# A change to a kernel

A Trainium2 kernel in raw Bass. Each change is traced through the code before it is run; then its result is given, and at the end why.

## The inputs

From the reference program:

~~~python
kernel_name = 'mk_xattn_ffn_d2_seqx_r8_369f1e'
~~~

The reference program's inputs, by name, type and shape:

~~~text
x: float32 [32, 64, 128]
ctx_1024: float32 [32, 64, 128]
mask_Bx1x1xS2_ff0: float32 [32, 1, 1, 64]
L0_xattn_w_q: float32 [128, 128]
L0_xattn_b_q: float32 [128]
L0_xattn_w_k: float32 [128, 128]
L0_xattn_b_k: float32 [128]
L0_xattn_w_v: float32 [128, 128]
L0_xattn_b_v: float32 [128]
L0_xattn_w_o: float32 [128, 128]
L0_xattn_b_o: float32 [128]
L0_ffn_shared_gate: float32 [128, 352]
L0_ffn_shared_up: float32 [128, 352]
L0_ffn_shared_down: float32 [352, 128]
L0_ffn_routed_gate: float32 [7, 128, 352]
L0_ffn_routed_up: float32 [7, 128, 352]
L0_ffn_routed_down: float32 [7, 352, 128]
L0_ffn_Wr: float32 [128, 7]
L0_ffn_routing_bias: float32 [7]
L1_xattn_tgt_bias: float32 [1, 1, 64, 64]
L1_xattn_src_wq: float32 [128, 128]
L1_xattn_src_bq: float32 [128]
L1_xattn_src_wk: float32 [128, 128]
L1_xattn_src_bk: float32 [128]
L1_xattn_src_wv: float32 [128, 128]
L1_xattn_src_bv: float32 [128]
L1_xattn_src_wo: float32 [128, 128]
L1_xattn_src_bo: float32 [128]
L1_xattn_tgt_wq: float32 [128, 128]
L1_xattn_tgt_bq: float32 [128]
L1_xattn_tgt_wk: float32 [128, 128]
L1_xattn_tgt_bk: float32 [128]
L1_xattn_tgt_wv: float32 [128, 128]
L1_xattn_tgt_bv: float32 [128]
L1_xattn_tgt_wo: float32 [128, 128]
L1_xattn_tgt_bo: float32 [128]
L1_xattn_lstm_w: float32 [384, 512]
L1_xattn_lstm_b: float32 [512]
L1_xattn_ffn_w1: float32 [128, 512]
L1_xattn_ffn_b1: float32 [512]
L1_xattn_ffn_w2: float32 [512, 128]
L1_xattn_ffn_b2: float32 [128]
L1_ffn_wg: float32 [128, 8]
L1_ffn_w1: float32 [8, 128, 512]
L1_ffn_b1: float32 [8, 512]
L1_ffn_w2: float32 [8, 512, 128]
L1_ffn_b2: float32 [8, 128]
~~~

## The kernel

This version passes the check below. Parts that the changes do not touch are left out, as marked.

~~~python
from contextlib import ExitStack
import concourse.bass as bass
import numpy as np
from concourse import mybir
F32 = mybir.dt.float32
U32 = mybir.dt.uint32
I32 = mybir.dt.int32
F32R = mybir.dt.float32r
ALU = mybir.AluOpType
ACT = mybir.ActivationFunctionType
AX = mybir.AxisListType
P = 128
D = 128
B, S = 32, 64
T = B * S
NT = T // P
H, DK = 16, 8
RG = 4
HR = H // RG
NC = H // 2
E0, HID = 8, 352
NR = E0 - 1
# ... lines 23 to 26 left out
LAST = {e: max(a for a, (x, _) in enumerate(CHUNKS) if x == e) for e in range(E0)}
# ... lines 28 to 32 left out
DR = D + 2
# ... lines 34 to 36 left out
GRP = T // 512
# ... lines 38 to 44 left out
ADDED_AT = [4 * hi + 7 for _, hi in GROUPS[:3]]
# ... lines 46 to 48 left out
N_COLS = C_B1 + E1 * NF
def wait(eng, sem, value):
    if isinstance(value, int) and value <= 0:
        return
    eng.wait_ge(sem, value)
# ... lines 54 to 78 left out
def known(v, *values):
    return isinstance(v, int) and v in values
def build(nc, io, out):
    with ExitStack() as ctx:
        def sb(name, shape, dt=F32):
            return ctx.enter_context(nc.sbuf_tensor(name, shape, dt))
        def psum(name, shape):
            return ctx.enter_context(nc.psum_tensor(name, shape, F32))
# ... lines 87 to 89 left out
        x_mid = nc.dram_tensor("x_mid", (T, D), F32, kind="Internal").ap()
        X = sb("X", [P, NT, D])
# ... lines 92 to 121 left out
        on = [sb(f"on{i}", [P, H, DK]) for i in range(2)]
        oT = [sb(f"oT{i}", [P, P]) for i in range(2)]
        xo = [sb(f"xo{i}", [P, D]) for i in range(2)]
        wat = sb("wat", [P, 12, D])
        wg = sb("wg", [P, E0, HID])
        wu = sb("wu", [P, E0, HID])
        wd = sb("wd", [P, E0, 3, D])
        lw = sb("lw", [P, 3, 4 * P])
        f1 = sb("f1", [P, 4 * P])
        f2 = sb("f2", [P, 4, D])
        wr = sb("wr", [P, 8])
        wg1 = sb("wg1", [P, E1])
        cols = sb("cols", [P, N_COLS])
        rows = sb("rows", [P, 2, D])
        rb = sb("rb", [P, NR])
        msk = sb("msk", [P, NT, S])
        tb = sb("tb", [P, S])
        ident = sb("ident", [P, P])
        sooner = sb("sooner", [P, P])
        same_b = sb("same_b", [P, P])
        hm = sb("hm", [P, HR])
        small = sb("small", [P, NR * NR + 2 * E1])
        before = small[:, 0:NR * NR]
        rev = small[:, NR * NR:NR * NR + E1]
        ebase = small[:, NR * NR + E1:]
# ... lines 147 to 154 left out
        token = sb("token", [P, NT])
# ... lines 156 to 168 left out
        b2r = sb("b2r", [P, E1, D])
# ... lines 170 to 173 left out
        w2s = sb("w2s", [P, E1, NF, D])
        hE = [sb(f"hE{i}", [P, NF, CAP]) for i in range(2)]
        lwo = hE[0][:, :, :].rearrange("p c t -> p (c t)")[:, 0:8 * P].rearrange("p (m g) -> p m g", m=2)
        l_bias = sb("l_bias", [P, 4])
        yo = [sb(f"yo{i}", [P, 3, D]) for i in range(2)]
        SC = psum("SC", [P, RG, 512])
        PJ = psum("PJ", [P, 512])
# ... lines 181 to 187 stand in the diff
            proj_done q_ready kexp_ready scores_done biased_done max_done soft_done exp_done
            pt_done pt_copied pv_done recip_done norm_done ot_done ot_copied wo_done xo_ready resid_done
            v_copied fold_done fold_copied l_bias_ready kv_copied g_done g_copied xtm_copied bo_added b2_added x_mid_stored x_mid_loaded
            route_step sig_ready route_done
            gu_done silu_done h_done down_done acc_done
            gates_done o_gate_done tanh_done o_done ab_done c_done tc_done h_ready
            f_done relu_done f2_done f_added rows_transposed rows_evacuated last_evacuated rows_logits rows_copied token_kept
            gate_step gexp_ready onehot_ready count_done slots_ready scattered
            xin_transposed xin_copied e1_done e1_relu_a e1_relu_v e2_done y_biased y_ready
            out_stored""".split()
        s = {n: sem(n) for n in names}
# ... lines 199 to 221 stand in the diff
                sp.dma_start(wd[:, :, c, :], io["wd"][:, c * P:c * P + P, :].rearrange("e p d -> p e d")
                             ).then_inc(s["moe0_w_loaded"], 16)
            sp.dma_start(wd[0:96, :, 2, :], io["wd"][:, 256:352, :].rearrange("e p d -> p e d")
                         ).then_inc(s["moe0_w_loaded"], 16)
            with sp.Fori(1, NU0 // 2) as g:
                load0(2 * g, 0)
                load0(2 * g + 1, 1)
            for dst, src in ((lw[:, :, :], io["lw"]), (f1[:, :], io["f1"]),
# ... lines 230 to 232 left out
                sp.dma_start(dst, src).then_inc(s["late_w_loaded"], 16)
            sp.wait_ge(s["zero_ready"], 1)
            sp.dma_start(slots_in.rearrange("(p r) d -> p (r d)", p=P), zeros).then_inc(s["zero_stored"], 16)
            def ctx_again(i):
                wait(sp, s["proj_done"], NU0 + 2 * i - 1)
                ctx_tile(i, 0)
            def expert_weights(e):
                sp.dma_start(w1s[:, bass.ds(e, 1), :].rearrange("p a f -> p (a f)"),
                             io["e1w1"][bass.ds(e * P, P), :]).then_inc(s["expert_w_loaded"], 16)
                sp.dma_start(w2s[:, bass.ds(e, 1), :, :].rearrange("p a c d -> p (a c) d"),
                             io["e1w2"][bass.ds(e * DFF, DFF), :].rearrange("(c p) d -> p c d", p=P)
                             ).then_inc(s["expert_w_loaded"], 16)
            ctx_again(0)
            sp.wait_ge(s["gu_done"], GRP * NCH)
            for dst, src in ((b2r[:, :, :], "b2r"), (earlier[:, :], "earlier")):
                sp.dma_start(dst, io[src]).then_inc(s["b2r_loaded"], 16)
            sp.wait_ge(s["acc_done"], GRP * E0 + 2)
            sp.dma_start(x_mid.rearrange("(i p) d -> p i d", p=P), X[:, :, :]).then_inc(s["x_mid_stored"], 16)
            expert_weights(0)
            sp.wait_ge(s["x_mid_stored"], 16)
            sp.wait_ge(s["ln_xn"], 3 * GRP)
            x_steps = x_mid.rearrange("(b i l) d -> l b i d", b=B, l=4)
            for l in range(4):
                sp.dma_start(X[32 * l:32 * l + 32, :, :], x_steps[l]).then_inc(s["x_mid_loaded"], 16)
            with sp.Fori(1, E1) as e:
# ... lines 258 to 261 left out
            sp.wait_ge(s["f_added"], NT)
            out_steps = out.rearrange("(b i l) d -> l b i d", b=B, l=4)
            for l in range(4):
                sp.dma_start(out_steps[l], X[32 * l:32 * l + 32, :, :]).then_inc(s["out_stored"], 16)
            sp.wait_ge(s["scattered"], 16 * NT)
            for e in range(E1):
                rows_e = slots_in[e * CAP:(e + 1) * CAP, :]
                sp.dma_start(xin[e][:, 0:2, :], rows_e[0:256, :].rearrange("(c p) d -> p c d", p=P)
                             ).then_inc(xin_loaded[e], 16)
                sp.dma_start(xin[e][0:64, 2, :], rows_e[256:CAP, :]).then_inc(xin_loaded[e], 16)
            sp.wait_ge(s["out_stored"], 64)
            for u in range(2):
                sp.wait_ge(y_added[u], 48 * E1 // 2)
        @block.gpsimd
        def _(pool):
# ... lines 277 to 281 left out
            pool.memset(zeros, 0.0).then_inc(s["zero_ready"], 1)
            for u in range(4):
                link(pool.memset(vblk[u][:, :, :, :, :], 0.0))
            for u in range(4):
                for h in range(2):
                    link(pool.memset(vblk[u][64 * h:64 * h + 64, :, :, h, DK:DK + 1], 1.0))
# ... lines 288 to 294 stand in the diff
                scaled(cols[:, C_BQ[a]:C_BQ[a] + 1], QSCALE)
            link(pool.tensor_tensor(cols[:, C_BO1:C_BO1 + 1], cols[:, C_BO1:C_BO1 + 1], cols[:, C_BO2:C_BO2 + 1],
                                    ALU.add))
            scaled(cols[:, C_LB:C_LB + 1], 0.5)
# ... lines 299 to 311 stand in the diff
                    resid(2 * e + u, u)
                    src, hi, lo = w[:, bass.ds(e, 1), :].rearrange("p a k -> p (a k)"), *(
                        part[:, bass.ds(e * HID, HID)] for part in parts)
                    pool.tensor_copy(hi, src).then_inc(s["w_rounded"], 1)
                    pool.wait_ge(s["w_rounded"], 2 * e + u + 1)
                    pool.tensor_tensor(lo, src, hi, ALU.subtract).then_inc(s["w_split"], 1)
            pool.sem_inc(s["resid_done"], 2)
            steps(pool, NU0 // 2, resid2)
            for q in range(1, GRP):
                pool.wait_ge(s["ln_evacuated"], GRP + q + 1)
                pool.tensor_tensor(*(a[:, q * 512:q * 512 + 512] for a in (xP[1], xnT, xP[0])), ALU.subtract
                                   ).then_inc(s["x_split"], 1)
            pool.wait_ge(s["late_w_loaded"], 16 * N_LATE)
# ... lines 325 to 329 left out
            pool.wait_ge(s["ln_evacuated"], 2 * GRP + 1)
            def kv_copy(i):
                pool.wait_ge(s["proj_done"], NU0 + 2 * i)
                pool.tensor_copy(kvs[1][:, :], xnT[:, bass.ds(i * P, P)]).then_inc(s["kv_copied"], 1)
            def tile(i, more):
                if more:
                    kv_copy(i + 1)
                pool.tensor_copy(xtm.rearrange("p (t b) -> p b t", b=B)[:, bass.ds(2 * i, 2), :],
                                 xnT[:, bass.ds(i * P, P)].rearrange("p (b t) -> p b t", b=2)).then_inc(s["xtm_copied"], 1)
            kv_copy(0)
            pool.wait_ge(s["ln_evacuated"], 3 * GRP)
# ... lines 341 to 344 left out
            pool.tensor_copy(XN[:, :, D + 1:D + 2], token[:, :].unsqueeze(2)).then_inc(s["token_kept"], 1)
            pool.wait_ge(s["slots_ready"], 1)
            pool.wait_ge(s["zero_stored"], 16)
            pool.wait_ge(s["token_kept"], 1)
            for i in range(NT):
                pool.indirect_dma_start(slots_in, bass.IndirectOffsetOnAxis(ap=slot[:, i:i + 1], axis=0),
# ... lines 351 to 353 left out
            for e in range(E1):
                p = e % 2
                pool.wait_ge(s["y_ready"], e + 1)
                for c, (_, w) in enumerate(SL):
                    pool.indirect_dma_start(out, bass.IndirectOffsetOnAxis(ap=home[0:w, e, c:c + 1], axis=0),
                                            yo[p][0:w, c, :], None, bounds_check=T - 1, oob_is_err=False,
# ... lines 360 to 366 stand in the diff
                    last = pe.transpose(bank[:, t * P:t * P + P], xn[m % 2][:, t, :], ident[:, :])
                last.then_inc(s["ln_transposed"], 1)
            def route_logits(g):
                pe.wait_ge(s["ln_evacuated"], GRP + g + 1)
                for t in range(4):
                    o, i = 32 * g + 8 * t, 4 * g + t
                    last = pe.matmul(PJ[:, o:o + 8], xnT[:, i * P:i * P + P], wr[:, :], start=True, stop=True)
                last.then_inc(s["logits_done"], 1)
            def proj(a, n, i, p):
# ... lines 376 to 385 left out
                wait(pe, s["kexp_ready"], n)
                xt = xnT[:, bass.ds(i * P, P)]
                pe.matmul(PJ[:, 0:P], wat[:, 4 * a, :], xt, start=True, stop=True)
                pe.matmul(PJ[:, P:2 * P], wat[:, 4 * a + 1, :], kvs[p][:, :], start=True, stop=True)
                pe.matmul(PJ[:, 2 * P:3 * P], kvs[p][:, :], wat[:, 4 * a + 2, :], start=True, stop=True
                          ).then_inc(s["proj_done"], 1)
            def keep_warm(bank, n):
                for _ in range(n):
                    pe.matmul(bank, warm[:, 0:P], warm[:, :], start=True, stop=True)
            def scores(n, p, read_sem, read_count):
                pe.wait_ge(s["q_ready"], n + 1)
                pe.wait_ge(s["kexp_ready"], n + 1)
                wait(pe, s[read_sem], read_count)
# ... lines 399 to 403 left out
            def probs_t(n, p):
                wait(pe, s["pt_copied"], 2 * n)
                pe.wait_ge(s["exp_done"], n + 1)
                for h in range(2):
                    for c in range(4):
                        last = pe.transpose(PT[:, h, c * P:c * P + P], sc[p][:, 8 * h + 2 * c:8 * h + 2 * c + 2, :],
                                            ident[:, :])
                    last.then_inc(s["pt_done"], 1)
            def pv(n, p, v):
                pe.wait_ge(s["v_copied"], n + 1)
                for c in range(NC):
                    if c % 4 == 0:
                        pe.wait_ge(s["pt_copied"], 2 * n + 1 + c // 4)
                    for b in range(2):
                        last = pe.matmul(MI[S * b:S * b + S, 18 * c:18 * c + 18], PTs[p][:, c, S * b:S * b + S],
                                         vblk[v][:, c, b, :, :], start=True, stop=True)
                last.then_inc(s["pv_done"], 1)
# ... lines 421 to 432 stand in the diff
                pe.matmul(MI[:, P:2 * P], oT[p][:, :], wat[:, 3, :], start=True, stop=True).then_inc(s["wo_done"], 1)
            def step0(n, v):
                p = v % 2
                if not known(n, 0):
                    probs_t(n - 1, 1 - p)
                if not known(n, NU0 - 1):
                    scores(n + 1, 1 - p, "soft_done", n + 1)
                if not known(n, 0, 1):
                    pe.wait_ge(s["norm_done"], n - 1)
                    if not known(n, 2):
                        out0(n - 3, 1 - p)
# ... lines 444 to 456 stand in the diff
            pe.wait_ge(s["norm_done"], NU0 - 1)
            out0(NU0 - 3, 1)
            out_t(NU0 - 2, 0)
            pe.wait_ge(s["ot_copied"], NU0 - 1)
# ... lines 461 to 466 stand in the diff
            out_t(NU0 - 1, 1)
            route_logits(0)
            out0(NU0 - 1, 1)
            pe.wait_ge(s["moe0_w_loaded"], 16 * N_MOE)
            pe.wait_ge(s["x0_split"], 1)
            for q in range(GRP):
                wait(pe, s["x_split"], q)
# ... lines 474 to 479 left out
                def down(e):
                    pe.wait_ge(s["h_done"], q * NCH + LAST[e] + 1)
                    pe.wait_ge(s["acc_done"], q * E0 + e + 1)
                    for t in range(4):
                        for c, (_, w) in enumerate(CH):
# ... lines 485 to 488 left out
                for a, (e, c) in enumerate(CHUNKS):
# ... lines 490 to 497 left out
                    if q == 0 and a == 16:
                        pe.wait_ge(s["xo_ready"], NU0)
                        rows_turned(GRP + 1, MI)
                    elif q == 0 and a == 18:
                        pe.wait_ge(s["ln_evacuated"], GRP + 2)
                        rows_turned(GRP + 2, MI)
# ... lines 504 to 506 left out
                    elif q == 0 and a == 21:
                        pe.wait_ge(s["ln_evacuated"], GRP + 3)
                        rows_turned(GRP + 3, MI)
                    elif q == 1 and a == 0:
                        route_logits(2)
                        route_logits(3)
                    elif q and a == 16:
                        pe.wait_ge(s["ln_evacuated"], 2 * GRP + q - 1)
# ... lines 515 to 520 stand in the diff
            for g in range(4):
                last = pe.matmul(SC[:, 2, g:g + 1], lw[:, 1, g * P:g * P + P], cols[:, C_BO1:C_BO1 + 1],
                                 start=True, stop=True)
            last.then_inc(s["fold_done"], 1)
            def step1(m, v, i):
                n, p = NU0 + m, v % 2
                if not known(m, NU1 - 2, NU1 - 1):
                    proj(1 + p, n + 2, i + 1, p)
                if not known(m, 0, 1):
                    out_t(n - 2, p)
                if not known(m, 0):
                    probs_t(n - 1, 1 - p)
                if not known(m, NU1 - 1):
                    scores(n + 1, 1 - p, "biased_done", m + 1)
                if not known(m, 0):
                    pe.wait_ge(s["ot_copied"], n - 1)
                    pv(n - 1, 1 - p, (v - 1) % 4)
            pe.wait_ge(s["ln_evacuated"], 2 * GRP + 1)
# ... lines 539 to 544 left out
            pe.wait_ge(s["ln_evacuated"], 3 * GRP - 1)
            rows_turned(3 * GRP - 1, MI)
            pe.wait_ge(s["ln_evacuated"], 3 * GRP)
# ... lines 548 to 554 left out
            OG = [MI, PJ]
            def gate_in(k, g):
                m = BLK * k + g
                wait(pe, s["g_copied"], m if m > BLK else m - 1)
                dst = SC[:, 2 + g % 2 if k == 0 else 2, 0:P]
                pe.matmul(dst, lw[:, 0, g * P:g * P + P], xtm[:, k * P:k * P + P], start=True, stop=False)
                pe.matmul(dst, lwo[:, 0, g * P:g * P + P], otm[0][:, k * P:k * P + P], start=False, stop=False)
                pe.matmul(dst, lwo[:, 1, g * P:g * P + P], otm[1][:, k * P:k * P + P], start=False, stop=True
                          ).then_inc(s["g_done"], 1)
            def preload(kp, j, copied):
                u = j % 2
                pe.wait_ge(s["g_copied"], copied)
                pe.matmul(SC[:, u, 0:3 * B], ident[:, :], G[kp][:, j, 0:3, :], start=True, stop=False)
                pe.matmul(OG[u][:, 0:B], ident[:, :], G[kp][:, j, 3, :], start=True, stop=False)
# ... lines 569 to 576 left out
            def rows_t(a, lo, hi):
                pe.wait_ge(s["ln_xn"], 3 * GRP + a + 1)
                wait(pe, s["rows_copied"], a)
                for i in range(lo, hi):
                    bank = PT[:, 1, (i - lo) * P:(i - lo) * P + P] if i - lo < 4 else PJ[:, 0:P]
                    last = pe.transpose(bank, XN[:, i, 0:D], ident[:, :])
                last.then_inc(s["rows_transposed"], 1)
            def rows_logits(a, lo, hi, bank):
                pe.wait_ge(s["rows_evacuated"], a + 1)
                for i in range(lo, hi):
                    o = 8 * (i - GROUPS[a][0])
                    last = pe.matmul(bank[:, o:o + 8], xnT[:, i * P:i * P + P], wg1[:, :], start=True, stop=True)
                if hi == GROUPS[a][1]:
                    last.then_inc(s["rows_logits"], 1)
            def lstm_step(k, kp, j, more):
# ... lines 592 to 616 left out
                if k >= 2:
                    if j == 0:
                        wait(pe, s["f_added"], k - 2)
                    ffn_out(k - 2, j, PT[:, 0, 0:P])
                if k >= 1:
                    wait(pe, s["relu_done"], 4 * (k - 1) + j)
# ... lines 623 to 649 left out
            for c in range(4):
                ffn_out(NT - 1, c, MI[:, 0:P])
# ... lines 652 to 657 left out
            pe.matmul(PJ[:, 0:P], sooner[:, :], hot, start=True, stop=True)
            pe.matmul(MI[:, 0:P], same_b[:, :], hot, start=True, stop=True).then_inc(s["count_done"], 1)
            def expert_in(e, p):
                pe.wait_ge(xin_loaded[e], 32)
                wait(pe, s["xin_copied"], e - 1)
                for c, (o, w) in enumerate(SL):
                    last = pe.transpose(PT[:, p, o:o + w], xin[e][0:w, c, 0:D], ident[0:w, 0:w])
                last.then_inc(s["xin_transposed"], 1)
            def expert_mid(e, p):
                pe.wait_ge(s["xin_copied"], e + 1)
                for c in range(NF):
                    if c % 2 == 0:
                        wait(pe, s["e1_relu_a"], 2 * e - 1 + c // 2)
                    else:
                        wait(pe, s["e1_relu_v"], 2 * e - 1 + c // 2)
                    pe.matmul(SC[:, c, 0:CAP], w1s[:, e, c * P:c * P + P], xsT[p][:, :], start=True, stop=True
                              ).then_inc(s["e1_done"], 1)
            def expert_out(e, p):
                pe.wait_ge(s["e1_relu_a"], 2 * e + 2)
                pe.wait_ge(s["e1_relu_v"], 2 * e + 2)
                wait(pe, s["y_biased"], e - 1)
                for t, (o, w) in enumerate(SL):
                    for c in range(NF):
                        last = pe.matmul(TPB[p][0:w, t * P:t * P + P], hE[p][:, c, o:o + w], w2s[:, e, c, :],
# ... lines 682 to 689 left out
            with pe.Fori(0, 4) as _:
                keep_warm(SC[:, 3, :], BURST)
            pe.wait_ge(s["expert_w_loaded"], 2 * 16 * E1)
# ... lines 693 to 696 left out
        def _(act):
            act.wait_ge(s["prep_done"], 1)
            def rows_kept(m, bank):
                q = m % GRP
                act.wait_ge(s["ln_transposed"], m + 1)
                if GRP <= m < 2 * GRP:
                    act.activation(xP[0][:, q * 512:q * 512 + 512], bank[:, :], ACT.Copy)
                act.activation(xnT[:, q * 512:q * 512 + 512], bank[:, :], ACT.Copy).then_inc(s["ln_evacuated"], 1)
            def q_copy(a, n, p):
                act.wait_ge(s["proj_done"], n + 1)
                act.activation(qT[p][:, :], PJ[:, 0:P], ACT.Identity, bias=cols[:, C_BQ[a]:C_BQ[a] + 1],
                               scale=QSCALE).then_inc(s["q_ready"], 1)
            def v_copy(n, v):
                wait(act, s["pv_done"], n - 3)
                for b in range(2):
                    src = PJ[64 * b:64 * b + 64, 2 * P:3 * P].rearrange("p (c h d) -> p c h d", c=NC, h=2)
                    for h in range(2):
                        last = act.activation(vblk[v][64 * h:64 * h + 64, :, b, h, 0:DK], src[:, :, h, :], ACT.Copy)
# ... lines 715 to 723 left out
            def ot_copy(a, n, p):
                act.wait_ge(s["ot_done"], n + 1)
                act.activation(oT[p][:, :], MI[:, 0:P], ACT.Identity, bias=cols[:, C_BV[a]:C_BV[a] + 1]
                               ).then_inc(s["ot_copied"], 1)
            def otm_copy(n, u, i):
                act.wait_ge(s["ot_done"], n + 1)
# ... lines 730 to 737 stand in the diff
                act.activation(xo[p][:, :], MI[:, P:2 * P], ACT.Copy).then_inc(s["xo_ready"], 1)
            def step0(n, v):
                p = v % 2
                if not known(n, NU0 - 2, NU0 - 1):
                    q_copy(0, n + 2, p)
                    v_copy(n + 2, (v + 2) % 4)
                if not known(n, 0):
                    pt_copy(n - 1, 1 - p)
                if not known(n, 0, 1):
                    ot_copy(0, n - 2, p)
# ... lines 748 to 756 stand in the diff
            xo_copy(NU0 - 3, 1)
            rows_kept(GRP, PJ)
            ot_copy(0, NU0 - 1, 1)
            xo_copy(NU0 - 2, 0)
            xo_copy(NU0 - 1, 1)
# ... lines 762 to 764 left out
            for q in range(GRP):
                for a in range(NCH):
# ... lines 767 to 770 left out
                    elif q == 0 and a in (17, 19, 21):
                        rows_kept(GRP + (a - 15) // 2, MI)
                    elif q == 1 and a == 4:
                        route_exp(4, NT, ROUTE_STEPS + 2)
                    elif q and a == 17:
                        rows_kept(2 * GRP + q - 1, MI)
# ... lines 777 to 780 left out
            def step1(m, v, i):
                n, p = NU0 + m, v % 2
                if not known(m, 0, 1):
                    otm_copy(n - 2, p, i - 1)
                if not known(m, NU1 - 2, NU1 - 1):
                    q_copy(1 + p, n + 2, p)
                    v_copy(n + 2, (v + 2) % 4)
                if not known(m, 0):
# ... lines 789 to 793 left out
            rows_kept(3 * GRP - 1, MI)
# ... lines 795 to 802 left out
            def relu(i, c, bank):
                act.wait_ge(s["f_done"], 4 * i + c + 1)
                act.activation(F1T[i % 2][:, c, :], bank, ACT.Relu, bias=cols[:, C_F1 + c:C_F1 + c + 1]
                               ).then_inc(s["relu_done"], 1)
            def lstm_pair(g, more):
                for kp in range(2):
                    for j in range(BLK):
# ... lines 810 to 815 left out
                        act.activation(th[u][:, 3, :], [MI, PJ][u][:, 0:B], ACT.Tanh).then_inc(s["o_done"], 1)
# ... lines 817 to 839 left out
            def expert(e, p):
                wait(act, s["e2_done"], e - 1)
                for c in (0, 2):
                    act.wait_ge(s["e1_done"], NF * e + c + 1)
                    act.activation(hE[p][:, c, :], SC[:, c, 0:CAP], ACT.Relu,
                                   bias=cols[:, bass.ds(C_B1 + NF * e + c, 1)]).then_inc(s["e1_relu_a"], 1)
                if not (isinstance(e, int) and e == E1 - 1):
                    xin_copy(e + 1, 1 - p)
            def y_scale(e, p):
                act.wait_ge(s["y_biased"], e + 1)
                for c, (_, w) in enumerate(SL):
                    last = act.activation(yo[p][0:w, c, :], yo[p][0:w, c, :], ACT.Copy, scale=xin[e][0:w, c, D:D + 1])
# ... lines 852 to 859 left out
        def _(dve):
            dve.wait_ge(s["x_loaded"], 16)
# ... lines 862 to 866 left out
            def moments(a, b):
                link(dve.tensor_tensor(mean[:, a:b], st[:, a:b, 1], st[:, a:b, 4], ALU.add))
                link(dve.tensor_scalar(mean[:, a:b], mean[:, a:b], 0.5, None, ALU.mult))
                link(dve.tensor_tensor(nw[:, a:b], st[:, a:b, 1], st[:, a:b, 4], ALU.subtract))
                link(dve.scalar_tensor_tensor(nw[:, a:b], nw[:, a:b], 0.25, nw[:, a:b], ALU.mult, ALU.mult))
            def variance(a, b):
                link(dve.tensor_tensor(var[:, a:b], st[:, a:b, 2], st[:, a:b, 5], ALU.add))
                link(dve.scalar_tensor_tensor(var[:, a:b], var[:, a:b], 1.0 / D, nw[:, a:b], ALU.mult, ALU.add))
                link(dve.tensor_scalar(var[:, a:b], var[:, a:b], EPS, None, ALU.add))
            def first_guess(a, b):
                link(dve.tensor_scalar(guess[:, a:b], var[:, a:b].bitcast(I32), 1, None, ALU.logical_shift_right))
                link(dve.tensor_scalar(rstd[:, a:b].bitcast(I32), guess[:, a:b], -1.0, float(0x5F3759DF), ALU.mult,
                                       ALU.add))
            def refine(a, b):
                link(dve.scalar_tensor_tensor(nw[:, a:b], rstd[:, a:b], -0.5, rstd[:, a:b], ALU.mult, ALU.mult))
                link(dve.tensor_tensor(nw[:, a:b], nw[:, a:b], var[:, a:b], ALU.mult))
                link(dve.scalar_tensor_tensor(rstd[:, a:b], nw[:, a:b], 1.5, rstd[:, a:b], ALU.add, ALU.mult))
            def rsqrt(a, b):
                moments(a, b)
                variance(a, b)
                first_guess(a, b)
                for _ in range(3):
                    refine(a, b)
            def stats(a, b):
                for i in range(a, b):
                    dve.bn_stats(st[:, i, :], X[:, i, :]).then_inc(s["ln_stats"], 1)
            def normalise(m):
                wait(dve, s["ln_transposed"], m - 1)
                for t in range(4):
                    i = 4 * (m % GRP) + t
                    last = dve.tensor_scalar(xn[m % 2][:, t, :], X[:, i, :], mean[:, i:i + 1], rstd[:, i:i + 1],
                                             ALU.subtract, ALU.mult)
                last.then_inc(s["ln_xn"], 1)
            def front(a, n, p):
                dve.wait_ge(s["q_ready"], n + 1)
                dve.wait_ge(s["v_copied"], n + 1)
                wait(dve, s["scores_done"], n - 1)
                k_in = PJ[:, P:2 * P].unsqueeze(1).broadcast_to([P, HR, P])
                alone = hm[:, :].unsqueeze(2).broadcast_to([P, HR, P])
                dve.scalar_tensor_tensor(kexp[p][:, :, :], k_in, cols[:, C_BK[a]:C_BK[a] + 1], alone, ALU.add, ALU.mult
                ).then_inc(s["kexp_ready"], 1)
            def soft(a, n, p, bias, between=None):
# ... lines 909 to 912 left out
                if a == 0:
                    dve.tensor_reduce(mx[p][:, :].rearrange("p (r j) -> p r j", r=RG), ps, AX.X, ALU.max
# ... lines 915 to 917 left out
                    wait(dve, s["pt_done"], 2 * (n - 1))
                    dve.wait_ge(s["max_done"], n + 1)
                    dve.tensor_tensor(t4, ps, mx[p][:, :].rearrange("p (r j) -> p r j", r=RG).unsqueeze(3).broadcast_to(
                        [P, RG, HR, S]), ALU.subtract).then_inc(s["soft_done"], 1)
                else:
                    wait(dve, s["pt_done"], 2 * (n - 1))
                    dve.tensor_tensor(t4, ps, bias.broadcast_to([P, H, S]).rearrange("p (r j) k -> p r j k", r=RG), ALU.add
# ... lines 925 to 928 left out
                    dve.tensor_reduce(mx[p][:, :], t, AX.X, ALU.max).then_inc(s["max_done"], 1)
                    dve.wait_ge(s["max_done"], n + 1)
                    dve.tensor_tensor(t, t, mx[p][:, :].unsqueeze(2).broadcast_to([P, H, S]), ALU.subtract
                                      ).then_inc(s["soft_done"], 1)
            def norm(n, p):
                dve.wait_ge(s["pv_done"], n + 1)
                o = MI[:, 0:18 * NC].rearrange("p (h d) -> p h d", h=H)
                dve.reciprocal(rs[p][:, :].unsqueeze(2), o[:, :, DK:DK + 1]).then_inc(s["recip_done"], 1)
                dve.wait_ge(s["recip_done"], n + 1)
# ... lines 938 to 950 stand in the diff
                soft(0, n, p, None)
                if not known(n, 0, 1):
# ... lines 953 to 958 stand in the diff
                else:
                    dve.wait_ge(s["ln_stats"], NT + 4)
                    moments(0, 4)
                    variance(0, 4)
                    first_guess(0, 4)
            steps4(dve, NU0, step0)
            norm(NU0 - 2, 0)
            for _ in range(3):
                refine(0, 4)
            normalise(GRP)
            norm(NU0 - 1, 1)
            dve.wait_ge(s["ln_evacuated"], GRP + 1)
            dve.tensor_tensor(*(a[:, 0:512] for a in (xP[1], xnT, xP[0])), ALU.subtract).then_inc(s["x0_split"], 1)
            routed = [0]
            def rlink(ins):
# ... lines 974 to 979 stand in the diff
                                ).then_inc(s["logits_copied"], 1)
                dve.wait_ge(s["logits_copied"], count)
                rlink(dve.tensor_tensor(r1[:, a:b, 0:NR], lg[:, a:b, 0:NR], rb[:, :].unsqueeze(1).broadcast_to([P, b - a, NR]),
                                        ALU.mult))
                rlink(dve.tensor_scalar(r1[:, a:b, 0:NR], r1[:, a:b, 0:NR], -88.0, None, ALU.max))
            def route_sigmoid(a, b, count):
                dve.wait_ge(s["sig_ready"], count)
                rlink(dve.tensor_scalar(r5[:, a:b, 0:NR], r1[:, a:b, 0:NR], 1.0, None, ALU.add))
                rlink(dve.reciprocal(r2[:, a:b, 0:NR], r5[:, a:b, 0:NR]))
                pr = r2[:, a:b, 0:NR]
                p_j = pr.unsqueeze(2).broadcast_to([P, b - a, NR, NR])
                p_e = pr.unsqueeze(3).broadcast_to([P, b - a, NR, NR])
                dve.tensor_tensor(ra[:, a:b, :, :], p_j, p_e, ALU.is_gt)
                rlink(dve.tensor_tensor(rbf[:, a:b, :, :], p_j, p_e, ALU.is_equal))
            def route_rank(a, b):
                flat = rbf[:, a:b, :, :].rearrange("p i e j -> p i (e j)")
                rlink(dve.tensor_tensor(flat, flat, before.unsqueeze(1).broadcast_to([P, b - a, NR * NR]), ALU.mult))
                rlink(dve.tensor_tensor(ra[:, a:b, :, :], ra[:, a:b, :, :], rbf[:, a:b, :, :], ALU.add))
            def route_weights(a, b):
                rlink(dve.tensor_reduce(r5[:, a:b, 0:NR], ra[:, a:b, :, :], AX.X, ALU.add))
                rlink(dve.scalar_tensor_tensor(r3[:, a:b, 0:NR], r5[:, a:b, 0:NR], 1.5, r2[:, a:b, 0:NR], ALU.is_lt,
                                               ALU.mult))
                rlink(dve.tensor_reduce(v1[:, a:b], r3[:, a:b, 0:NR], AX.X, ALU.add))
                rlink(dve.reciprocal(v2[:, a:b], v1[:, a:b]))
                rlink(dve.tensor_tensor(r4[:, a:b, 0:NR], r3[:, a:b, 0:NR],
                                        v2[:, a:b].unsqueeze(2).broadcast_to([P, b - a, NR]), ALU.mult))
            def root_of(a, b, at):
                if at == 10:
                    dve.wait_ge(s["ln_stats"], NT + b if a == 4 and b == NT else 2 * NT + b)
                    moments(a, b)
                    variance(a, b)
                elif at == 12:
                    first_guess(a, b)
                    refine(a, b)
                elif at == 13:
                    refine(a, b)
                    refine(a, b)
            def between(q, a):
                if q == 0:
# ... lines 1019 to 1025 left out
                    elif a in (6, 8, 9):
                        i = {6: 4, 8: 8, 9: 12}[a]
                        dve.wait_ge(s["resid_done"], 2 + i + 4)
                        stats(i, i + 4)
                    elif a in (14, 16, 19):
                        normalise(GRP + {14: 1, 16: 2, 19: 3}[a])
# ... lines 1032 to 1042 left out
                if a == 9:
                    dve.wait_ge(s["acc_done"], q * E0 + 2)
                    stats(4 * q - 4, 4 * q)
                elif a == 14:
                    normalise(2 * GRP + q - 1)
                root_of(4 * q - 4, 4 * q, a)
            dve.wait_ge(s["zero_stored"], 16)
            dve.sem_inc(s["acc_done"], 2)
            for q in range(GRP):
                def acc(e):
# ... lines 1053 to 1055 left out
                    if e == 0:
                        x4 = X[:, 4 * q:4 * q + 4, :].rearrange("p a d -> p (a d)")
                        dve.tensor_tensor(x4, PT[:, e % 2, :], x4, ALU.add).then_inc(s["acc_done"], 1)
                        return
                    for t in range(4):
                        xt = X[:, 4 * q + t, :]
                        last = dve.scalar_tensor_tensor(xt, PT[:, e % 2, t * P:t * P + P], r4[:, 4 * q + t, e - 1:e], xt,
                                                        ALU.mult, ALU.add)
# ... lines 1064 to 1078 left out
            stats(12, NT)
            dve.wait_ge(s["late_w_loaded"], 16 * N_LATE)
            dve.wait_ge(s["fold_done"], 1)
            dve.tensor_tensor(l_bias[:, :], SC[:, 2, 0:4], cols[:, C_LB:C_LB + 4], ALU.add).then_inc(s["l_bias_ready"], 1)
            def step1(m, v, i):
                n, p = NU0 + m, v % 2
                soft(1 + p, n, p, tb[:, :].unsqueeze(1) if p else msk[:, bass.ds(i, 1), :],
                     lambda: known(m, 0, 1) or norm(n - 2, p))
                if not known(m, NU1 - 2, NU1 - 1):
                    front(1 + p, n + 2, p)
            front(1, NU0, 0)
            dve.wait_ge(s["ln_stats"], 3 * NT)
            rsqrt(12, NT)
            front(2, NU0 + 1, 1)
            normalise(3 * GRP - 1)
# ... lines 1094 to 1096 left out
            def add_tile(i, bank):
                dve.wait_ge(s["f2_done"], i + 1)
                xt = X[:, i, :]
                dve.tensor_tensor(xt, bank, xt, ALU.add).then_inc(s["f_added"], 1)
            def tile_stats(i):
                dve.wait_ge(s["f_added"], i + 1)
                dve.bn_stats(st[:, i, :], X[:, i, :]).then_inc(s["ln_stats"], 1)
            def row(i):
                return dve.tensor_scalar(XN[:, i, 0:D], X[:, i, :], mean[:, i:i + 1], rstd[:, i:i + 1],
                                         ALU.subtract, ALU.mult)
            def copy_logits(a):
                lo, hi = GROUPS[a]
                src = PT[:, 1, :] if a < 3 else SC[:, 0, :]
                dve.wait_ge(s["rows_logits"], a + 1)
                dve.tensor_copy(lg[:, lo:hi, :], src[:, 0:8 * (hi - lo)].rearrange("p (i e) -> p i e", e=E1)
                                ).then_inc(s["rows_copied"], 1)
            def of_group(a, lo, hi, r):
                if r == 2:
                    dve.wait_ge(s["ln_stats"], 3 * NT + hi)
                    moments(lo, hi)
                elif r == 3:
                    variance(lo, hi)
                elif r == 4:
                    first_guess(lo, hi)
                elif r in (5, 6, 7):
                    refine(lo, hi)
# ... lines 1123 to 1134 left out
            for t in range(S):
                u = t % 2
                dve.wait_ge(s["tanh_done"], t + 1)
                dve.scalar_tensor_tensor(lb[u][:, :], th[u][:, 0, :], 1.0, th[u][:, 1, :], ALU.add, ALU.mult)
                dve.scalar_tensor_tensor(la[u][:, :], th[u][:, 2, :], 1.0, c2[1 - u][:, :], ALU.add, ALU.mult
                                         ).then_inc(s["ab_done"], 1)
                dve.wait_ge(s["ab_done"], t + 1)
                dve.scalar_tensor_tensor(c2[u][:, :], la[u][:, :], 0.5, lb[u][:, :], ALU.mult, ALU.add
# ... lines 1143 to 1145 left out
                dve.scalar_tensor_tensor(Hall[:, t, :], th[u][:, 3, :], 1.0,
                                         tc[u][:, :], ALU.add, ALU.mult).then_inc(s["h_ready"], 1)
                if t < NT // 2:
                    x2 = X[:, 2 * t:2 * t + 2, :]
                    dve.tensor_tensor(x2, x2, rows[:, 1:2, :].broadcast_to([P, 2, D]), ALU.add).then_inc(s["b2_added"], 1)
# ... lines 1151 to 1162 left out
            add_tile(NT - 1, MI[:, 0:P])
            tile_stats(NT - 1)
            dve.wait_ge(s["ln_stats"], 4 * NT)
            rsqrt(11, NT)
# ... lines 1167 to 1177 left out
            def wide(v):
                return v[:, :].unsqueeze(2).broadcast_to([P, NT, E1])
            dve.wait_ge(s["rows_copied"], 4)
            link(dve.tensor_reduce(v1[:, :], lg[:, :, :], AX.X, ALU.max))
            link(dve.tensor_tensor(r1[:, :, :], lg[:, :, :], wide(v1), ALU.subtract))
            dve.wait_ge(s["gexp_ready"], 1)
            link(dve.tensor_reduce(v2[:, :], r1[:, :, :], AX.X, ALU.add))
            link(dve.reciprocal(v3[:, :], v2[:, :]))
            link(dve.tensor_tensor(r2[:, :, :], r1[:, :, :], wide(v3), ALU.mult))
            link(dve.tensor_reduce(v1[:, :], r2[:, :, :], AX.X, ALU.max))
            link(dve.tensor_tensor(r4[:, :, :], r2[:, :, :], wide(v1), ALU.is_ge))
            link(dve.tensor_tensor(r4[:, :, :], r4[:, :, :], rev.unsqueeze(1).broadcast_to([P, NT, E1]), ALU.mult))
            link(dve.tensor_reduce(v2[:, :], r4[:, :, :], AX.X, ALU.max))
# ... lines 1191 to 1193 left out
            link(dve.tensor_copy(r1[:, :, :].rearrange("p i e -> p (i e)"), MI[:, 0:P]))
            src, dst = r1, r2
            for d in (1, 2, 4, 8):
                link(dve.tensor_copy(dst[:, 0:d, :], src[:, 0:d, :]))
                link(dve.tensor_tensor(dst[:, d:NT, :], src[:, d:NT, :], src[:, 0:NT - d, :], ALU.add))
                src, dst = dst, (r4 if dst is r2 else r2)
            link(dve.tensor_tensor(r5[:, :, :], src[:, :, :], r1[:, :, :], ALU.subtract))
            link(dve.tensor_tensor(r5[:, :, :].rearrange("p i e -> p (i e)"), PJ[:, 0:P],
                                   r5[:, :, :].rearrange("p i e -> p (i e)"), ALU.add))
            link(dve.tensor_reduce(r1[:, 0, :], PT[:, 0, 0:P].rearrange("p (i e) -> p e i", i=NT), AX.X, ALU.add))
            link(dve.tensor_tensor(r5[:, :, :], r5[:, :, :], r1[:, 0:1, :].broadcast_to([P, NT, E1]), ALU.add))
            link(dve.tensor_tensor(r5[:, :, :], r5[:, :, :], r3[:, :, :], ALU.mult))
            link(dve.tensor_reduce(v2[:, :], r5[:, :, :], AX.X, ALU.add))
            link(dve.tensor_tensor(r4[:, :, :], r3[:, :, :], ebase.unsqueeze(1).broadcast_to([P, NT, E1]), ALU.mult))
            link(dve.tensor_reduce(v3[:, :], r4[:, :, :], AX.X, ALU.add))
            link(dve.tensor_scalar(v4[:, :], v2[:, :], CAP - 0.5, None, ALU.is_lt))
            link(dve.tensor_tensor(v3[:, :], v3[:, :], v2[:, :], ALU.add))
            link(dve.scalar_tensor_tensor(v3[:, :], v3[:, :], -NOWHERE, v4[:, :], ALU.add, ALU.mult))
            link(dve.tensor_scalar(v3[:, :], v3[:, :], NOWHERE, None, ALU.add))
            link(dve.tensor_copy(XN[:, :, D:D + 1], v1[:, :].unsqueeze(2)))
            dve.tensor_copy(slot[:, :], v3[:, :]).then_inc(s["slots_ready"], 1)
            def expert(e, p):
                dve.wait_ge(xin_loaded[e], 32)
                dve.tensor_scalar(home[:, e, 0:2], xin[e][:, 0:2, D + 1], NOWHERE, None, ALU.add)
                dve.tensor_scalar(home[0:64, e, 2:3], xin[e][0:64, 2, D + 1:D + 2], NOWHERE, None, ALU.add)
                wait(dve, s["e2_done"], e - 1)
                for c in (1, 3):
                    dve.wait_ge(s["e1_done"], NF * e + c + 1)
                    dve.tensor_scalar(hE[p][:, c, :], SC[:, c, 0:CAP], cols[:, bass.ds(C_B1 + NF * e + c, 1)], 0.0,
                                      ALU.add, ALU.max).then_inc(s["e1_relu_v"], 1)
                dve.wait_ge(s["e2_done"], e + 1)
                wait(dve, y_added[p], 48 * (e // 2))
                bias = b2r[:, bass.ds(e, 1), :]
                dve.tensor_tensor(yo[p][:, 0:2, :], TPB[p][:, 0:2 * P].rearrange("p (c d) -> p c d", c=2),
                                  bias.broadcast_to([P, 2, D]), ALU.add)
                dve.tensor_tensor(yo[p][0:64, 2:3, :], TPB[p][0:64, 2 * P:3 * P].unsqueeze(1), bias[0:64, :, :],
                                  ALU.add).then_inc(s["y_biased"], 1)
            dve.wait_ge(s["b2r_loaded"], 16)
            for e in range(E1):
                expert(e, e % 2)
def kernel(**inputs):
# ... lines 1235 to 1240 left out
    io = {}
    io["x"] = a["x"].reshape(T, D)
    io["ctxT"] = a["ctx_1024"].reshape(T, D).T
    io["wat"] = _np.stack(
        [a["L0_xattn_w_q"].T, a["L0_xattn_w_k"].T, a["L0_xattn_w_v"].T, a["L0_xattn_w_o"].T]
        + [a[f"L1_xattn_{m}_w{n}"].T if n == "o" else a[f"L1_xattn_{m}_w{n}"]
           for m in ("src", "tgt") for n in "qkvo"], axis=1)
# ... lines 1248 to 1253 left out
    for name, part in (("wg", "gate"), ("wu", "up")):
        io[name] = _np.concatenate([a[f"L0_ffn_shared_{part}"][None], a[f"L0_ffn_routed_{part}"]]).transpose(
            1, 0, 2).reshape(D, E0 * HID)[:, order].reshape(D, E0, HID)
# ... lines 1257 to 1289 left out
    io["token"] = ((slot_row % B) * S + 4 * slot_tile + slot_row // B - NOWHERE).astype(f)
# ... lines 1291 to 1300 left out
~~~

## The check

Each version is built for the chip and then run in the instruction-level simulator with its race detector on. The run must end, and the outputs must be finite and agree with the reference within bounds. A version can fail by a data race, a semaphore race, a deadlock, NaN or inf, wrong values, a read of memory that it has not written, or a refusal by the build. The simulator fills memory that was never written with NaN and refuses most reads of bytes that still belong to an earlier tile.

## Change 1, to the kernel above

~~~diff
--- before.py
+++ after.py
@@ -181,7 +181,7 @@
         PT = psum("PT", [P, 2, 512])
         MI = psum("MI", [P, 512])
         TPB = [MI, PJ]
-        names = """x_loaded consts_loaded expert_w_loaded attn_w_loaded moe0_w_loaded late_w_loaded b2r_loaded zero_ready zero_stored
+        names = """x_loaded first_loaded consts_loaded expert_w_loaded attn_w_loaded moe0_w_loaded late_w_loaded b2r_loaded zero_ready zero_stored
             prep_done prep_step
             ln_stats ln_newton ln_xn ln_transposed ln_evacuated logits_done logits_copied
             x0_split x_split w_rounded w_split
@@ -199,23 +199,28 @@
         kv_loaded = [sem(f"kv_loaded{i}") for i in range(2)]
         xin_loaded = [sem(f"xin_loaded{i}") for i in range(E1)]
         y_added = [sem(f"y_added{i}") for i in range(2)]
-        N_CONST, N_ATTN, N_MOE, N_LATE = 10, 1, 5, 8
+        N_FIRST, N_CONST, N_MOE, N_LATE = 3, 7, 5, 8
         block = ctx.enter_context(nc.Block())
         @block.sync
         def _(sp):
-            sp.dma_start(X[:, :, :], io["x"].rearrange("(i p) d -> p i d", p=P)).then_inc(s["x_loaded"], 16)
-            for dst, src in ((ident, "ident"), (cols, "cols"), (hm, "hm"), (small, "small"), (rows, "rows"),
-                             (rb, "rb"), (sooner, "sooner"), (wr, "wr"), (wg1, "wg1"), (token, "token")):
-                sp.dma_start(dst[:].rearrange("p a b -> p (a b)") if len(dst.shape) == 3 else dst[:, :],
-                             io[src]).then_inc(s["consts_loaded"], 16)
-            sp.dma_start(wat[:, :, :], io["wat"]).then_inc(s["attn_w_loaded"], 16)
+            x_tiles = io["x"].rearrange("(i p) d -> p i d", p=P)
+            sp.dma_start(X[:, 0:4, :], x_tiles[:, 0:4, :]).then_inc(s["x_loaded"], 16)
+            for dst, src in ((ident, "ident"), (cols, "cols"), (hm, "hm")):
+                sp.dma_start(dst[:, :], io[src]).then_inc(s["first_loaded"], 16)
+            sp.dma_start(wat[:, 0:4, :], io["wat"][:, 0:4, :]).then_inc(s["attn_w_loaded"], 16)
             def ctx_tile(i, p):
                 sp.dma_start(kvs[p][:, :], io["ctxT"][:, bass.ds(i * P, P)]).then_inc(kv_loaded[p], 16)
             def load0(n, p):
                 wait(sp, s["proj_done"], n - 1)
                 ctx_tile(n, p)
             load0(0, 0)
+            sp.dma_start(X[:, 4:NT, :], x_tiles[:, 4:NT, :]).then_inc(s["x_loaded"], 16)
             load0(1, 1)
+            for dst, src in ((rows, "rows"), (small, "small"), (rb, "rb"), (sooner, "sooner"), (wr, "wr"), (wg1, "wg1"),
+                             (token, "token")):
+                sp.dma_start(dst[:].rearrange("p a b -> p (a b)") if len(dst.shape) == 3 else dst[:, :],
+                             io[src]).then_inc(s["consts_loaded"], 16)
+            sp.dma_start(wat[:, 4:12, :], io["wat"][:, 4:12, :]).then_inc(s["attn_w_loaded"], 16)
             sp.dma_start(wg[:, :, :], io["wg"]).then_inc(s["moe0_w_loaded"], 16)
             sp.dma_start(wu[:, :, :], io["wu"]).then_inc(s["moe0_w_loaded"], 16)
             for c in range(2):
@@ -288,7 +293,7 @@
             link(pool.memset(warm[:, :], 0.0))
             link(pool.memset(c2[1][:, :], 0.0))
             pool.memset(h_zero[:, :], 0.0).then_inc(s["h_ready"], 1)
-            pool.wait_ge(s["consts_loaded"], 16 * N_CONST)
+            pool.wait_ge(s["first_loaded"], 16 * N_FIRST)
             def scaled(ap, factor):
                 link(pool.tensor_scalar(ap, ap, factor, None, ALU.mult))
             for a in range(3):
@@ -299,13 +304,13 @@
             scaled(cols[:, C_LB + 2:C_LB + 4], 0.5)
             pool.sem_inc(s["prep_done"], 1)
             pool.wait_ge(s["ln_xn"], GRP)
-            pool.tensor_tensor(X[:, :, :], X[:, :, :], rows[:, 0:1, :].broadcast_to([P, NT, D]), ALU.add
-                               ).then_inc(s["bo_added"], 1)
-            pool.wait_ge(s["bo_added"], 1)
+            pool.wait_ge(s["consts_loaded"], 16 * N_CONST)
             pool.wait_ge(s["moe0_w_loaded"], 16 * N_MOE)
             def resid(n, p):
+                xt = X[:, bass.ds(n, 1), :].rearrange("p a d -> p (a d)")
+                pool.tensor_tensor(xt, xt, rows[:, 0, :], ALU.add).then_inc(s["bo_added"], 1)
+                pool.wait_ge(s["bo_added"], n + 1)
                 pool.wait_ge(s["xo_ready"], n + 1)
-                xt = X[:, bass.ds(n, 1), :].rearrange("p a d -> p (a d)")
                 pool.tensor_tensor(xt, xo[p][:, :], xt, ALU.add).then_inc(s["resid_done"], 1)
             def resid2(e, _):
                 for u, (w, parts) in enumerate(((wg, wgP), (wu, wuP))):
@@ -360,7 +365,7 @@
                                             compute_op=ALU.add).then_inc(y_added[p], 16)
         @block.tensor
         def _(pe):
-            pe.wait_ge(s["consts_loaded"], 16 * N_CONST)
+            pe.wait_ge(s["first_loaded"], 16 * N_FIRST)
             def rows_turned(m, bank):
                 pe.wait_ge(s["ln_xn"], m + 1)
                 for t in range(4):
@@ -421,12 +426,10 @@
             def out_t(n, p):
                 pe.wait_ge(s["norm_done"], n + 1)
                 pe.transpose(MI[:, 0:P], on[p][:, :, :], ident[:, :]).then_inc(s["ot_done"], 1)
-            for q in range(GRP):
-                wait(pe, s["ln_evacuated"], q - 1)
-                rows_turned(q, TPB[q % 2])
-            pe.wait_ge(s["attn_w_loaded"], 16 * N_ATTN)
+            rows_turned(0, MI)
+            pe.wait_ge(s["attn_w_loaded"], 16)
             pe.wait_ge(s["prep_done"], 1)
-            pe.wait_ge(s["ln_evacuated"], GRP)
+            pe.wait_ge(s["ln_evacuated"], 1)
             def out0(n, p):
                 pe.wait_ge(s["ot_copied"], n + 1)
                 wait(pe, s["xo_ready"], n)
@@ -444,13 +447,20 @@
                     out_t(n - 2, p)
                 if not known(n, NU0 - 3, NU0 - 2, NU0 - 1):
                     proj(0, n + 3, n + 3, 1 - p)
-                if not known(n, 0):
+                if known(n, 0):
+                    for q in (2, 3):
+                        pe.wait_ge(s["ln_evacuated"], q)
+                        rows_turned(q, MI)
+                else:
+                    if known(n, 1):
+                        pe.wait_ge(s["ln_evacuated"], GRP)
                     wait(pe, s["ot_copied"], n - 1)
                     wait(pe, s["xo_ready"], n - 2)
                     pv(n - 1, 1 - p, (v - 1) % 4)
             proj(0, 0, 0, 0)
             scores(0, 0, "soft_done", 0)
             proj(0, 1, 1, 1)
+            rows_turned(1, MI)
             proj(0, 2, 2, 0)
             steps4(pe, NU0, step0)
             probs_t(NU0 - 1, 1)
@@ -461,6 +471,7 @@
             pe.wait_ge(s["xo_ready"], NU0 - 2)
             pv(NU0 - 1, 1, (NU0 - 1) % 4)
             pe.wait_ge(s["kexp_ready"], NU0)
+            pe.wait_ge(s["consts_loaded"], 16 * N_CONST)
             rows_turned(GRP, PJ)
             pe.wait_ge(s["norm_done"], NU0)
             out0(NU0 - 2, 0)
@@ -515,6 +526,7 @@
                         rows_turned(2 * GRP + q - 1, MI)
                 down(E0 - 1)
             pe.wait_ge(s["prep_done"], 2)
+            pe.wait_ge(s["attn_w_loaded"], 32)
             pe.wait_ge(s["h_done"], GRP * NCH)
             for u in range(2):
                 pe.matmul(SC[:, u, :], wat[:, 7 + 4 * u, :], lw[:, 1, :], start=True, stop=True)
@@ -730,8 +742,7 @@
                 act.activation(otm[u].rearrange("p (t b) -> p b t", b=B)[:, bass.ds(2 * i, 2), :],
                                MI[:, 0:P].rearrange("p (b t) -> p b t", b=2), ACT.Identity,
                                bias=cols[:, C_BV[1 + u]:C_BV[1 + u] + 1]).then_inc(s["ot_copied"], 1)
-            for q in range(GRP):
-                rows_kept(q, TPB[q % 2])
+            rows_kept(0, MI)
             def xo_copy(n, p):
                 act.wait_ge(s["wo_done"], n + 1)
                 act.wait_ge(s["resid_done"], n + 1)
@@ -748,9 +759,13 @@
                 if not known(n, 0, 1, 2):
                     xo_copy(n - 3, 1 - p)
                 exp(n, p)
+                if known(n, 0):
+                    rows_kept(2, MI)
+                    rows_kept(3, MI)
             for n in range(2):
                 q_copy(0, n, n)
                 v_copy(n, n)
+            rows_kept(1, MI)
             steps4(act, NU0, step0)
             pt_copy(NU0 - 1, 1)
             ot_copy(0, NU0 - 2, 0)
@@ -938,13 +953,21 @@
                 wait(dve, s["ot_done"], n - 1)
                 dve.tensor_tensor(on[p][:, :, :], o[:, :, 0:DK], rs[p][:, :].unsqueeze(2).broadcast_to([P, H, DK]),
                                   ALU.mult).then_inc(s["norm_done"], 1)
-            stats(0, NT)
+            stats(0, 4)
+            dve.wait_ge(s["ln_stats"], 4)
+            rsqrt(0, 4)
+            normalise(0)
+            dve.wait_ge(s["x_loaded"], 32)
+            stats(4, NT)
             dve.wait_ge(s["ln_stats"], NT)
-            rsqrt(0, NT)
-            for q in range(GRP):
-                normalise(q)
+            moments(4, NT)
+            variance(4, NT)
+            first_guess(4, NT)
             dve.wait_ge(s["prep_done"], 1)
             front(0, 0, 0)
+            for _ in range(3):
+                refine(4, NT)
+            normalise(1)
             front(0, 1, 1)
             def step0(n, v):
                 p = v % 2
@@ -953,6 +976,9 @@
                     norm(n - 2, p)
                 if not known(n, NU0 - 2, NU0 - 1):
                     front(0, n + 2, p)
+                    if known(n, 0):
+                        normalise(2)
+                        normalise(3)
                 elif known(n, NU0 - 2):
                     dve.wait_ge(s["resid_done"], 2 + 4)
                     stats(0, 4)
@@ -974,6 +1000,7 @@
                 routed[0] += 1
                 ins.then_inc(s["route_step"], 1)
                 dve.wait_ge(s["route_step"], routed[0])
+            dve.wait_ge(s["consts_loaded"], 16 * N_CONST)
             def route_in(a, b, count):
                 dve.wait_ge(s["logits_done"], b // 4)
                 dve.tensor_copy(lg[:, a:b, :], PJ[:, 8 * a:8 * b].rearrange("p (i e) -> p i e", e=8)
~~~

### Trace

1. The diff, hunk by hunk.
- Names: adds `first_loaded`.
- SP loads: the `X` load is split into tiles 0:4 and 4:NT, both incrementing `x_loaded`. `wat` is split into 0:4 and 4:12, both on `attn_w_loaded`. Three constants go to `first_loaded`; seven stay on `consts_loaded`.
- Pool: prep waits `first_loaded`. The `rows` add moves from one pass over X into `resid`, with `bo_added` at n + 1, behind a `consts_loaded` wait.
- PE: starts on `first_loaded`. Turns 0 to 3 all use bank MI and are spread over the prologue and step 0. Later come waits on `consts_loaded` and on `attn_w_loaded` 32.
- ACT: `rows_kept(0..3, MI)` is spread the same way.
- DVE: stats, rsqrt and normalise are split at tile 4, with an `x_loaded` 32 wait, and a `consts_loaded` wait comes before routing.

2. Counts. `first_loaded` receives ident, cols, hm: 3 x 16 = 48 = 16 * N_FIRST. `consts_loaded` receives rows, small, rb, sooner, wr, wg1, token: 7 x 16 = 112 = 16 * N_CONST. Each waiter of either semaphore asks for the full total, so the order in which those transfers land does not matter.

3. `x_loaded`. The issue order on SP is X[:, 0:4], ident, cols, hm, wat 0:4, `load0(0, 0)`, X[:, 4:NT], `load0(1, 1)`. Does anything hold the second X load until the first has landed? `load0(0, 0)` calls `wait(sp, s["proj_done"], -1)`, and the helper returns at `value <= 0`. SP therefore issues the second load without any wait, and both transfers can be in flight on one semaphore.

4. DVE opens with `dve.wait_ge(s["x_loaded"], 16)` and then runs `stats(0, 4)`, which reads X[:, 0:4]. The reachable total is 32. Sixteen can be formed from, say, 10 engine increments of the first load and 6 of the second. The Trainium skill's DMA page says that two DMAs in flight that share a semaphore can satisfy a wait before the earlier one has fully landed, and that completion is not FIFO per issuing engine. Each ring being consumed in order does not help: one engine may be done with both loads while another has finished neither. So the wait at 16 can be met by different increments, and the read of X tiles 0 to 3 has no sound order behind it.

5. Could something else order that wait? Before it, DVE waits on nothing. The second load is not behind any DVE event either: its issue precedes every nonzero `proj_done` wait. Nothing closes this one. The later wait at 32 is a full total and is sound, but it comes after `normalise(0)`.

6. `attn_w_loaded`. PE waits 16 before its first `proj`, which reads `wat[:, 0:3, :]`. The 4:12 load is issued after `load0(1, 1)`, whose wait is on `proj_done` 0 and is skipped, then after seven constants. No wait on SP lies between the two wat loads. PE's wait comes after `rows_turned(0, MI)`, which needs DVE work, so the second load may well be in flight by then. This is the same fault a second time. The wait at 32 before the fold matmuls is sound.

7. Does the kernel elsewhere use a partial wait on a shared DMA semaphore? `kv_loaded` is one per parity and `xin_loaded` one per expert; `moe0_w_loaded`, `late_w_loaded` and `expert_w_loaded` are waited in full where shown. `dve.wait_ge(s["b2r_loaded"], 16)` looks partial against two increments of 16. It stands at the end, after `count_done`; whether PE waits for 32 first is in left-out lines. It does not excuse step 4.

8. Deadlock at the start. PE: turn 0, proj 0, scores 0, proj 1, turn 1, proj 2. ACT: kept 0, q/v 0, q/v 1, kept 1. DVE: `normalise(0)`, front 0, `normalise(1)`, front 1. `normalise(1)` waits on `ln_transposed` 0, which is skipped. Front 0 needs q_ready 1 and v_copied 1, which ACT gives before kept 1. If proj 2 waits for kexp 2, front 1 follows `normalise(1)` and depends on q/v 1 only. These queues advance.

9. Step 0, n = 0. PE does scores 1 (soft_done 1), proj 3, then turn 2 at `ln_evacuated` 2 and turn 3 at 3. DVE: soft 0, front 2, `normalise(2)` needing ln_transposed 1, `normalise(3)` needing 2. ACT: q/v 2, exp 0, kept 2, kept 3. No cycle appears.

10. Bank MI. Turn 1 overwrites MI after PE waited `ln_evacuated` 1; turns 2 and 3 wait on 2 and 3. At n = 1, `pe.wait_ge(s["ln_evacuated"], GRP)` precedes `pv(0)`, so MI is empty of turn 3. proj 4 at n = 1 reads xnT tile 4, evacuated by kept 1, which PE already covered with its wait at 3. That is ordered.

11. Pool's residual. `pool.wait_ge(s["ln_xn"], GRP)` puts the X writes after all four normalises. The first add is waited at `bo_added` n + 1 before the second; for n = 0, 1, 15 the values are 1, 2, 16. DVE's restats wait on `resid_done`, so they follow both adds. `rows` is covered by the `consts_loaded` wait.

12. Remaining readers of the late constants: `wr`, `wg1` and `sooner` sit behind PE's new wait before `route_logits(0)`, `rb`, `small` and DVE's own read of `rows` behind DVE's new wait, and `token` behind Pool's `consts_loaded` wait. `cols` and `hm` follow `first_loaded` through `prep_done`, which comes before `front(0, 0)`. The statistics for 4:NT use separate columns from 0:4.

13. Weighing. The earliest fault is the wait on `x_loaded` at 16, which increments of two unordered loads can meet; `attn_w_loaded` at 16 repeats it. The mixture is a property of the semaphore use, so a detector should report a semaphore race before any value is compared. A data race on X would be the derived form. The remaining doubt is whether the detector treats loads of one queue as completing in order. The forecast is a semaphore race at `x_loaded`.

Verdict before the run: it fails with a semaphore race (chance of passing: 9 in 100).

### Result

The version failed with a semaphore race.

~~~text
SemaphoreRace: DVE (I-6001) waits for semaphore $100 x_loaded >= 16, which can be met by SP (I-52) (incremented it to 16) and also by SP (I-58) (incremented it to 32): on hardware the wait may pass after either.
~~~

## Trying a fix

Steps 3 and 4 found this fault: SP (I-52) and SP (I-58) are likely the `X[:, 0:4, :]` and `X[:, 4:NT, :]` loads, both on `x_loaded`, and DVE (I-6001) waits there for 16. Step 6 found its twin on `attn_w_loaded`. Each later load needs its own semaphore.

~~~diff
--- before.py
+++ after.py
@@ -182,5 +182,5 @@
         MI = psum("MI", [P, 512])
         TPB = [MI, PJ]
-        names = """x_loaded first_loaded consts_loaded expert_w_loaded attn_w_loaded moe0_w_loaded late_w_loaded b2r_loaded zero_ready zero_stored
+        names = """x_loaded x_rest_loaded first_loaded consts_loaded expert_w_loaded attn_w_loaded attn_rest_loaded moe0_w_loaded late_w_loaded b2r_loaded zero_ready zero_stored
             prep_done prep_step
             ln_stats ln_newton ln_xn ln_transposed ln_evacuated logits_done logits_copied
@@ -215,5 +215,5 @@
                 ctx_tile(n, p)
             load0(0, 0)
-            sp.dma_start(X[:, 4:NT, :], x_tiles[:, 4:NT, :]).then_inc(s["x_loaded"], 16)
+            sp.dma_start(X[:, 4:NT, :], x_tiles[:, 4:NT, :]).then_inc(s["x_rest_loaded"], 16)
             load0(1, 1)
             for dst, src in ((rows, "rows"), (small, "small"), (rb, "rb"), (sooner, "sooner"), (wr, "wr"), (wg1, "wg1"),
@@ -221,5 +221,5 @@
                 sp.dma_start(dst[:].rearrange("p a b -> p (a b)") if len(dst.shape) == 3 else dst[:, :],
                              io[src]).then_inc(s["consts_loaded"], 16)
-            sp.dma_start(wat[:, 4:12, :], io["wat"][:, 4:12, :]).then_inc(s["attn_w_loaded"], 16)
+            sp.dma_start(wat[:, 4:12, :], io["wat"][:, 4:12, :]).then_inc(s["attn_rest_loaded"], 16)
             sp.dma_start(wg[:, :, :], io["wg"]).then_inc(s["moe0_w_loaded"], 16)
             sp.dma_start(wu[:, :, :], io["wu"]).then_inc(s["moe0_w_loaded"], 16)
@@ -527,5 +527,5 @@
                 down(E0 - 1)
             pe.wait_ge(s["prep_done"], 2)
-            pe.wait_ge(s["attn_w_loaded"], 32)
+            pe.wait_ge(s["attn_rest_loaded"], 16)
             pe.wait_ge(s["h_done"], GRP * NCH)
             for u in range(2):
@@ -958,5 +958,5 @@
             rsqrt(0, 4)
             normalise(0)
-            dve.wait_ge(s["x_loaded"], 32)
+            dve.wait_ge(s["x_rest_loaded"], 16)
             stats(4, NT)
             dve.wait_ge(s["ln_stats"], NT)
~~~

Each of the four semaphores now receives one load of 16 and is waited at its full total, so no other transfer can meet a wait. Load order and the early start stay. Two more semaphores are taken from the 256 on the core, of which some are reserved. The remaining risk is a left-out wait on the old counts, or a second fault in the rearranged prologue that the race report hid; the traced queues and bank MI show none. Chance of passing: 87 in 100.

The patched version passed the check.

The pass confirms that the split loads, the early start and the rearranged prologue run clean once the waits are separated; the patched version was not run on a chip. The patch cures the fault and gives up nothing of the change except two more semaphores. No run tested the `wat` hunks alone, so whether the check asks for them is not shown. By the rule they are needed, since nothing orders the second `wat` load after the first or after the wait of PE for 16. A wait on SP between the loads would also order them, at the price of their overlap.

## Why change 1 failed

The deciding rule is on the Trainium skill's DMA page. A DMA's 16 counts arrive per engine, completion is not FIFO per issuing engine, and two DMAs in flight on one semaphore can fill a count before the earlier one has landed. The kernel before the change had one X load and one `wat` load, so 16 was the whole total of each.

A chip could be harmed: DVE could take statistics from X bytes not yet landed. The page reports stale partitions from this pattern on trn2.

The trace in hindsight. The forecast before the first run was right. Steps 3 to 5 decided it, and they hold. Step 13's doubt, whether the detector lets loads of one queue count as ordered, is settled for this wait: for the two X loads it does not. Step 6's second fault on `attn_w_loaded` is absent from the patched version; that the check would have reported it is likely, not run. Step 7 left `b2r_loaded` open on left-out lines, and the pass raised no complaint there.

To carry over. When one DMA load is split so that a consumer may start on the first part, check that each part has its own semaphore, or that no wait asks for less than the full total while both can be in flight; issue order on SP does not order the counts.
